# A change to a kernel

A Trainium2 kernel in raw Bass. Each change is traced through the code before it is run; then its result is given, and at the end why.

## The inputs

The reference program's inputs, by name, type and shape:

~~~text
x: float32 [32, 32, 256]
ctx_512: float32 [32, 257, 128]
L0_xattn_Wq: float32 [256, 256]
L0_xattn_bq: float32 [256]
L0_xattn_Wk: float32 [128, 256]
L0_xattn_bk: float32 [256]
L0_xattn_Wv: float32 [128, 256]
L0_xattn_bv: float32 [256]
L0_xattn_Wo: float32 [256, 256]
L0_xattn_bo: float32 [256]
L0_attn_gain: float32 []
L0_attn_w_q: float32 [256, 256]
L0_attn_w_k: float32 [256, 256]
L0_attn_w_v: float32 [256, 256]
L0_attn_w_o: float32 [256, 256]
L0_ffn_gate_w: float32 [8, 256]
L0_ffn_beta: float32 [8]
L0_ffn_gate_proj_w: float32 [8, 256, 512]
L0_ffn_up_proj_w: float32 [8, 256, 512]
L0_ffn_down_proj_w: float32 [8, 512, 256]
L0_ffn_shared_gate_w: float32 [1, 256, 512]
L0_ffn_shared_up_w: float32 [1, 256, 512]
L0_ffn_shared_down_w: float32 [1, 512, 256]
~~~

## The kernel

This version passes the check below. Parts that the changes do not touch are left out, as marked.

~~~python
import concourse.bass as bass
from concourse import mybir
from contextlib import ExitStack
F32 = mybir.dt.float32
F32R = mybir.dt.float32r
F16 = mybir.dt.float16
I32 = mybir.dt.int32
U32 = mybir.dt.uint32
ALU = mybir.AluOpType
ACT = mybir.ActivationFunctionType
AX = mybir.AxisListType
B, S, E = 32, 32, 256
LK, C = 257, 128
H, D = 16, 16
NE, M = 8, 512
P = 128
TOK = B * S
NT = TOK // P
SPT = P // S
G = 4
UW = 65
VP = 66
WW = 264
WD = WW + 16
TILES = (2 * TOK + NE * (P - 1)) // P
LN_EPS = 1e-5
MP_EPS = 1e-4
MP_MIX = 0.5 / (0.5 ** 2 + 0.5 ** 2) ** 0.5
ATT_SHIFT = -20.0
VW = S + 1
EARLY = 6
FAR = 16384.0
RW = E + 8
NR = 4
NV = 6
def perceiver_kernel(nc, a, out, xs_dram):
    ctx = ExitStack()
    with ctx:
        def sb(name, shape, dt=F32, stack=ctx):
            return stack.enter_context(nc.sbuf_tensor(name, shape, dt))
        def sem(name):
            return ctx.enter_context(nc.semaphore(name))
        quad = ctx.enter_context(nc.psum_tensor("quad", [P, 4, 512], F32))
        bank = [quad[:, i, :] for i in range(4)] + [ctx.enter_context(nc.psum_tensor(f"bank{i}", [P, 512], F32)) for i in range(4, 8)]
        ident = sb("ident", [P, P])
        ident16 = sb("ident16", [P, P], F16)
        head_mask = sb("head_mask", [P, 8, 16])
        tri = sb("tri", [P, P])
        far_f = [sb(f"far_f{i}", [P, P]) for i in range(2)]
        far = [sb(f"far{i}", [P, P], F16) for i in range(2)]
        ones = sb("ones", [P, P])
        iota_i = sb("iota_i", [P, 32], I32)
# ... lines 53 to 55 left out
        x = sb("x", [P, NT, E])
        xrows = sb("xrows", [P, NT, RW])
        xn = xrows[:, :, 0:E]
        pad_row = sb("pad_row", [P, RW])
        xnT = sb("xnT", [P, 2, TOK])
        acc = sb("acc", [P, NT, E])
# ... lines 62 to 109 left out
        wdn = sb("wdn", [P, NE, 4, E], F32, sc)
        xrow = [sb(f"xrow{i}", [P, RW], F32, sc) for i in range(NR)]
        ghit = [sb(f"ghit{i}", [P, 2], F32, sc) for i in range(2)]
        gsel = [sb(f"gsel{i}", [P, 1], F32, sc) for i in range(NR)]
# ... lines 114 to 127 left out
        before = sb("before", [P, NE, NT + 1], F32, sc)
# ... lines 129 to 144 left out
        def s_(names):
            return [sem(n) for n in names.split()]
        ld_x, ld_w, ld_m, ld_b, ld_s, ld_e, ld_d, xs_pad = s_("ld_x ld_w ld_m ld_b ld_s ld_e ld_d xs_pad")
        ld_x0, ld_q, ld_k, ld_v, ld_g = s_("ld_x0 ld_q ld_k ld_v ld_g")
        ld_c = s_("ld_c0 ld_c1")
        pool_k, pool_c, dve_c, act_c = s_("pool_k pool_c dve_c act_c")
# ... lines 151 to 155 left out
        ln1_stat, ln1_dev = s_("ln1_stat ln1_dev")
        w4_sq, w4_rt, w4_n, w4_ps, w4_ok = s_("w4_sq w4_rt w4_n w4_ps w4_ok")
        LNT_ps, lnt_out, Q_ps, q_out, qm_ok = s_("LNT_ps lnt_out Q_ps q_out qm_ok")
        K0_ps, K1_ps, k0_out, k1_out, V_ps, v_his, v_los = s_("K0_ps K1_ps k0_out k1_out V_ps v_his v_los")
        S_ps, mx, exps, p_his, p_los, p_last = s_("S_ps mx exps p_his p_los p_last")
        U_ps, u_out = s_("U_ps u_out")
        turned = s_("turned0 turned1 turned2")
        ud = s_("ud0 ud1 ud2 ud3")
        VL_ps, vl_out, cat_ok, CC_ps, cc_out, WO_ps, x2_ok, x2_st, BO_ps, bo_ok = s_("VL_ps vl_out cat_ok CC_ps cc_out WO_ps x2_ok x2_st BO_ps bo_ok")
        eps_ok, w4_dev, den_ok = s_("eps_ok w4_dev den_ok")
        QK_ps, qk_out, sq_ok, ss_ok, rt_ok, VT_ps, vt_out = s_("QK_ps qk_out sq_ok ss_ok rt_ok VT_ps vt_out")
        qn_ok, SB_ps, exb, far_ok, OB_ps, o_out, W2_ps, x3_ok = s_("qn_ok SB_ps exb far_ok OB_ps o_out W2_ps x3_ok")
        LG_ps, both_ok, RK_ps, gl_ok, ge_ok, te_ok, slot_ok, scat = s_("LG_ps both_ok RK_ps gl_ok ge_ok te_ok slot_ok scat")
        row_in = s_("row_in0 row_in1 row_in2 row_in3")
# ... lines 170 to 172 left out
        N_BIAS = 3
        x_rows = a["x"].rearrange("b s e -> (b s) e").rearrange("(t p) e -> p t e", p=P)
        out_rows = out[0:TOK, :].rearrange("(t p) e -> p t e", p=P)
        def diag(t):
            return wide[t % 2][:, :].rearrange("p (h c) -> p h c", h=4)[:, :, 0:4 * UW].rearrange("p h (g c) -> p g h c", c=UW)[:, :, :, 0:D]
        def sums(t):
            rows = wide[t % 2][:, 0:4 * WW].rearrange("p (h c) -> p h c", h=4)
            return rows[:, :, 0:4 * UW].rearrange("p h (g c) -> p g h c", c=UW)[:, :, :, UW - 1], rows[:, :, 4 * UW:WW].rearrange("p h g -> p g h")
        def wait(eng, s, v):
            if not isinstance(v, int) or v > 0:
                eng.wait_ge(s, v)
        def heads(v):
            return v.rearrange("p (h d) -> p h d", d=D)
        def pair(p):
            return slice(2 * p * P, (2 * p + 2) * P)
        def qk_bank(t):
            return bank[t % 3] if t < EARLY else bank[7 if t == EARLY else 6]
        def vt_bank(p):
            return bank[3 if p < EARLY // 2 else 7]
        with nc.Block() as block:
            @block.sync
            def _(sp):
                def context(g):
                    sp.dma_start(cT[g % 2][:, :, :], a["ctxT"][g]).then_inc(ld_c[g % 2], 16)
# ... lines 197 to 209 left out
                def turn(n):
                    wait(sp, U_ps, n - 2)
                    for h in range(2):
                        sp.wait_ge(p_los, 2 * n + h + 1)
                        sp.dma_start(pT[n % 3][:, h, :, :], p16[n % 2][:, h, :, :, :].rearrange("p a g k -> p (a g k)"),
                                     transpose=True).then_inc(turned[n % 3], 16)
                turn(0)
                for n in range(B):
                    t, j = divmod(n, 4)
                    if n + 1 < B:
                        turn(n + 1)
                    if j == 0:
                        wait(sp, cat_ok, t - 1)
                    sp.wait_ge(u_out, n + 1)
                    sp.wait_ge(p_last, n + 1)
                    for h in range(4):
                        sp.dma_start(wide[t % 2][32 * j:32 * j + 32, h * WW:(h + 1) * WW], un[j][32 * h:32 * h + 32, :]).then_inc(ud[j], 16)
                    if j == 1 and t + 2 < NT:
                        sp.wait_ge(V_ps, 4 * t + 4)
                        context(t + 2)
                    if n == 3:
                        sp.wait_ge(pool_k, 3)
                        sp.dma_start(xs_dram.rearrange("(j p) e -> p j e", p=P),
                                     pad_row[:, :].rearrange("p (a e) -> p a e", a=1).to_broadcast([P, TILES, RW])).then_inc(xs_pad, 16)
                sp.wait_ge(WO_ps, NT)
                sp.dma_start(sgu[:, 0, :, :], a["L0_ffn_shared_gate_w"].rearrange("a (k p) m -> p (a k) m", p=P)).then_inc(ld_s, 16)
                sp.dma_start(sgu[:, 1, :, :], a["L0_ffn_shared_up_w"].rearrange("a (k p) m -> p (a k) m", p=P)).then_inc(ld_s, 16)
                sp.dma_start(sdn[:, :, :], a["L0_ffn_shared_down_w"].rearrange("a (k p) n -> p (a k) n", p=P)).then_inc(ld_s, 16)
                for e in range(NE):
                    sp.dma_start(wgu[:, e, 0, :, :], a["L0_ffn_gate_proj_w"][e].rearrange("(k p) m -> p k m", p=P)).then_inc(ld_e, 16)
                    sp.dma_start(wgu[:, e, 1, :, :], a["L0_ffn_up_proj_w"][e].rearrange("(k p) m -> p k m", p=P)).then_inc(ld_e, 16)
                sp.wait_ge(W2_ps, NT)
                for e in range(NE):
                    sp.dma_start(wdn[:, e, :, :], a["L0_ffn_down_proj_w"][e].rearrange("(k p) n -> p k n", p=P)).then_inc(ld_d, 16)
                def rows_in(n):
                    sp.dma_start(xrow[n % NR][:, :], xs_dram[n * P:(n + 1) * P, :]).then_inc(row_in[n % NR], 16)
                for t in range(NT):
                    sp.wait_ge(y_out, t + 1)
                    sp.dma_start(out_rows[:, t, :], acc[:, t, :]).then_inc(stored, 16)
                    if t == NT // 2:
                        sp.wait_ge(scat, 16 * 2 * NT)
                        for n in range(NR):
                            rows_in(n)
                for n in range(NR, TILES):
                    sp.wait_ge(XT_ps, n - NR + 1)
                    sp.wait_ge(g_hit, n - NR + 1)
                    sp.wait_ge(added, 16 * (n - NR + 1))
                    rows_in(n)
                sp.wait_ge(added, 16 * TILES)
                sp.wait_ge(stored, 16 * NT)
            @block.gpsimd
            def _(pool):
                links = [0]
                def link(ins):
                    links[0] += 1
                    ins.then_inc(pool_c, 1)
                    pool.wait_ge(pool_c, links[0])
                link(pool.memset(ident[:, :], 0.0))
                pool.affine_select(out=ident[:, :], in_=ident[:, :], compare_op=ALU.not_equal, fill=1.0,
                                   base=0, pattern=[[-1, P]], channel_multiplier=1).then_inc(id_ok, 1)
                pool.memset(eps_ln[:, :], LN_EPS).then_inc(eps_ok, 1)
                link(pool.memset(head_mask[:, :, :], 1.0))
                link(pool.affine_select(out=head_mask[:, :, :], in_=head_mask[:, :, :], compare_op=ALU.is_ge, fill=0.0,
                                        base=0, pattern=[[-16, 8], [0, 16]], channel_multiplier=1))
                link(pool.affine_select(out=head_mask[:, :, :], in_=head_mask[:, :, :], compare_op=ALU.is_ge, fill=0.0,
                                        base=15, pattern=[[16, 8], [0, 16]], channel_multiplier=-1))
                pool.tensor_tensor(out=mask4[:, :], in0=head_mask[:, 0:4, 0], in1=head_mask[:, 4:8, 0], op=ALU.add).then_inc(mask_ok, 1)
                for i in range(NV):
# ... lines 278 to 281 left out
                pool.memset(vT[:, :, :, S:VW], 1.0).then_inc(vt_ones, 1)
                link(pool.affine_select(out=tri[:, :], in_=tri[:, :], compare_op=ALU.is_ge, fill=0.0,
                                        base=-1, pattern=[[1, P]], channel_multiplier=-1))
                pool.iota(iota_i[:, :], pattern=[[1, 32]], base=0, channel_multiplier=0).then_inc(pool_k, 1)
                pool.dma_start(bo[:, :], a["L0_xattn_bo"].partition_broadcast(P)).then_inc(ld_b, 16)
                pool.dma_start(beta[:, :], a["L0_ffn_beta"].partition_broadcast(P)).then_inc(ld_b, 16)
                pool.dma_start(gain[:, :], a["L0_attn_gain"].partition_broadcast(P)).then_inc(ld_b, 16)
                link(pool.memset(xrows[:, :, E:RW], 0.0))
                pool.iota(xrows[:, :, E:E + 1].bitcast(I32), pattern=[[P, NT], [0, 1]], base=0, channel_multiplier=1).then_inc(pool_k, 1)
                link(pool.memset(pad_row[:, :], 0.0))
                pool.iota(pad_row[:, E:E + 1].bitcast(I32), pattern=[[1, 1]], base=TOK, channel_multiplier=1).then_inc(pool_k, 1)
                def masked_q(t):
                    pool.wait_ge(q_out, t + 1)
                    wait(pool, S_ps, 8 * (t - 1))
                    for f in range(2):
                        pool.tensor_tensor(out=qm[t % 2][:, f, :, :, :],
                                           in0=q_sb[t % 2][:, f, :].rearrange("p (b a q) -> p b a q", a=1, q=S).to_broadcast([P, 4, 4, S]),
                                           in1=mask4[:, :].rearrange("p (a h b) -> p a h b", a=1, b=1).to_broadcast([P, 4, 4, S]),
                                           op=ALU.mult).then_inc(qm_ok, 1)
                def split(n, h):
                    h2 = slice(2 * h, 2 * h + 2)
                    pool.wait_ge(exps, 4 * n + 2 * h + 2)
                    if h == 0 and n >= 2:
                        pool.wait_ge(turned[(n - 2) % 3], 32 * ((n - 2) // 3 + 1))
                    pool.tensor_scalar(out=p16[n % 2][:, h, 0, :, :], in0=prob[n % 4][:, h2, 0:256], scalar1=1.0, scalar2=0.0,
                                       op0=ALU.mult, op1=ALU.add).then_inc(p_his, 1)
                    pool.wait_ge(p_his, 2 * n + h + 1)
                    pool.tensor_tensor(out=p16[n % 2][:, h, 1, :, :], in0=prob[n % 4][:, h2, 0:256], in1=p16[n % 2][:, h, 0, :, :],
                                       op=ALU.subtract).then_inc(p_los, 1)
                def bias(t):
                    pool.wait_ge(ln_rows, t + 1)
                    pool.tensor_tensor(out=x[:, t, :], in0=x[:, t, :], in1=bo_f[:, :], op=ALU.add).then_inc(res_bias, 1)
                pool.wait_ge(mask_ok, 1)
                masked_q(0)
                for n in range(B):
                    t, j = divmod(n, 4)
                    split(n, 0)
                    split(n, 1)
                    wait(pool, ud[j], 64 * t)
                    pool.tensor_copy(un[j][:, 4 * UW:WW], prob[n % 4][:, :, 256:257].rearrange("p g a -> p (g a)")).then_inc(p_last, 1)
                    if j == 0 and t < NT - 1:
                        masked_q(t + 1)
                    if n == 1:
                        pool.wait_ge(ld_g, 32)
                        pool.tensor_copy(clb[:, :, :], clT[:, :].rearrange("p (b a) -> p b a", a=1).to_broadcast([P, B, S])).then_inc(cl_ok, 1)
                    if n == 2:
                        pool.wait_ge(w4_rt, 1)
                        for w in range(4):
                            for o in range(2):
                                pool.tensor_scalar(out=wraw[:, w, o, :], in0=wraw[:, w, o, :], scalar1=wsc[:, w, o:o + 1], scalar2=1.0,
                                                   op0=ALU.mult, op1=ALU.mult).then_inc(w4_n, 1)
                    if n in (4, 5):
                        i = n - 4
                        link(pool.memset(far_f[i][:, :], 0.0))
                        for b in range(4):
                            link(pool.affine_select(out=far_f[i][:, :].rearrange("p (n k) -> p n k", n=8), in_=far_f[i][:, :].rearrange("p (n k) -> p n k", n=8),
                                                    compare_op=ALU.not_equal, fill=(1.0, FAR)[i], base=-S * b, pattern=[[-1, 8], [0, 16]],
                                                    channel_multiplier=1))
                            link(pool.affine_select(out=far_f[i][:, :], in_=far_f[i][:, :], compare_op=ALU.not_equal, fill=(1.0, -FAR)[i],
                                                    base=-(S * b + 8), pattern=[[0, P]], channel_multiplier=1))
                        pool.tensor_copy(far[i][:, :], far_f[i][:, :]).then_inc(far_ok, 1)
                    if n == 3:
                        pool.wait_ge(bo_ok, 1)
                        bias(0)
                        bias(1)
                    if j == 1 and 1 <= t and t + 1 < NT:
                        bias(t + 1)
                pool.wait_ge(slot_ok, 1)
                pool.wait_ge(xs_pad, 16)
                pool.wait_ge(info_ok, 1)
                for t in range(NT):
                    for r in range(2):
                        pool.indirect_dma_start(xs_dram, bass.IndirectOffsetOnAxis(ap=sl_i[:, r, t:t + 1], axis=0),
                                                xrows[:, t, :], None).then_inc(scat, 16)
                pool.wait_ge(stored, 16 * NT)
                for n in range(TILES):
                    pool.wait_ge(y_out, NT + n + 1)
                    wait(pool, added, 16 * n)
# ... lines 360 to 362 left out
            def _(act):
                def copy(o, i):
                    return act.activation(o, i, ACT.Copy)
                def deviation(done, signal, i):
                    tiles = slice(0, EARLY) if i == 0 else slice(EARLY, NT)
                    act.wait_ge(done, i + 1)
                    act.activation(ln_rs[:, tiles], ln_mv[:, tiles, 1], ACT.Sqrt, bias=eps_ln[:, 0:1]).then_inc(signal, 1)
                def n2_out_(p):
                    act.wait_ge(N2_ps, p + 1)
                    copy(xnT[:, :, pair(p)], bank[6][:, :].rearrange("p (k n) -> p k n", k=2)).then_inc(n2_out, 1)
                def n3_out_(p):
                    act.wait_ge(N3_ps, p + 1)
                    copy(xnT[:, :, pair(p)], bank[2 + p % 2][:, :].rearrange("p (k n) -> p k n", k=2)).then_inc(n3_out, 1)
                def qk_out_(t):
                    act.wait_ge(QK_ps, t + 1)
                    wait(act, ss_ok, t - 1)
                    act.activation(sq[t % 2][:, :], qk_bank(t)[:, :], ACT.Square).then_inc(sq_ok, 1)
                    copy(qk[:, t, :], qk_bank(t)[:, :]).then_inc(qk_out, 1)
                def vt_out_(p):
                    act.wait_ge(VT_ps, p + 1)
                    copy(vT[:, :, 8 * p:8 * p + 8, 0:S], vt_bank(p)[:, :].rearrange("p (h b s) -> p h b s", h=2, b=8)).then_inc(vt_out, 1)
                def root(g):
                    act.wait_ge(ss_ok, 4 * g + 4)
                    act.activation(rn[:, 4 * g:4 * g + 4, :], ss[:, 4 * g:4 * g + 4, :], ACT.Sqrt).then_inc(rt_ok, 1)
                def weights_(t):
                    act.wait_ge(SB_ps, t + 1)
                    if t == 0:
                        act.wait_ge(p_los, 2 * B)
                        act.wait_ge(p_last, B)
                    elif t >= 4:
                        act.wait_ge(OB_ps, t - 3)
                    act.activation(prob[t % 4][:, :, 0:256], quad[:, :, 0:256], ACT.Exp, bias=shift_c[:, 0:1]).then_inc(exb, 1)
                def first_norm(i, tiles):
                    act.wait_ge(ln1_stat, i + 1)
                    act.activation(ln_rs[:, tiles], ln_mv[:, tiles, 1], ACT.Sqrt, bias=eps_ln[:, 0:1]).then_inc(ln1_dev, 1)
                def k_out(m, f):
                    act.wait_ge((K0_ps, K1_ps)[f], m + 1)
                    wait(act, S_ps, 2 * (m - 3) + f + 1)
                    act.activation(kT[m % 3][:, f, :], bank[6 + f][:, 0:LK], ACT.Identity, bias=bqkv[:, 1, f:f + 1]).then_inc((k0_out, k1_out)[f], 1)
                def v_hi_(m):
                    act.wait_ge(V_ps, m + 1)
                    wait(act, U_ps, m - NV + 1)
                    copy(v_hi[m % NV][:, :, :, 0:64].rearrange("p t g d -> p (t g) d"), bank[5][:, :].rearrange("p (n d) -> p n d", d=64)).then_inc(v_his, 1)
                def lnt_out_(t):
                    act.wait_ge(LNT_ps, t + 1)
                    copy(xnT[:, :, t * P:(t + 1) * P], bank[4][:, 0:2 * P].rearrange("p (k n) -> p k n", k=2)).then_inc(lnt_out, 1)
                def cc_out_(t):
                    act.wait_ge(CC_ps, t + 1)
                    copy(ccT[t % 2][:, :, :], bank[4][:, 0:2 * P].rearrange("p (k n) -> p k n", k=2)).then_inc(cc_out, 1)
                def exp_(m, h):
                    act.wait_ge(mx, 2 * m + h + 1)
                    if h == 0:
                        wait(act, p_los, 2 * (m - 3))
                        wait(act, p_last, m - 3)
                    for g in (2 * h, 2 * h + 1):
                        act.activation(prob[m % 4][:, g, :], quad[:, g, 0:LK], ACT.Exp, bias=negmax[m % 4][:, g:g + 1]).then_inc(exps, 1)
                def u_out_(n):
                    act.wait_ge(U_ps, n + 1)
                    wait(act, ud[n % 4], 64 * (n // 4))
                    copy(un[n % 4][:, 0:4 * UW], bank[7][:, 0:4 * UW]).then_inc(u_out, 1)
# ... lines 423 to 445 left out
                exp_(2, 1)
                for n in range(B - 3):
                    t, j = divmod(n, 4)
                    exp_(n + 3, 0)
                    if n + 4 < B:
                        k_out(n + 4, 0)
                    if t >= 1 and j == 3:
                        cc_out_(t - 1)
                    if n + 4 < B:
                        k_out(n + 4, 1)
                    exp_(n + 3, 1)
                    if n + 4 < B:
                        v_hi_(n + 4)
                    if j == 1 and t + 2 < NT:
                        lnt_out_(t + 2)
                    if n == 0:
                        act.wait_ge(ld_m, 64)
                    if n in (0, 1):
                        for w in (2 * n, 2 * n + 1):
                            for o in range(2):
                                act.activation(wsq[:, w, o, :], wraw[:, w, o, :], ACT.Square, accum_out=wss[:, w, o:o + 1]).then_inc(w4_sq, 1)
                    if n == 1:
                        act.wait_ge(w4_sq, 8)
                        act.activation(wsc[:, :, :], wss[:, :, :], ACT.Sqrt).then_inc(w4_dev, 1)
                    if t in (1, 2) and j in (0, 3):
                        i = 2 * (t - 1) + j // 3
                        act.wait_ge(w4_ps, i + 1)
                        copy(w4T[:, i % 2, 2 * (i // 2):2 * (i // 2) + 2, :], bank[4][:, :].rearrange("p (w o) -> p w o", w=2)).then_inc(w4_ok, 1)
                    u_out_(n)
                deviation(n2_stat, n2_dev, 0)
                u_out_(B - 3)
                n2_out_(0)
                cc_out_(NT - 2)
                u_out_(B - 2)
                qk_out_(0)
                n2_out_(1)
                qk_out_(1)
                vt_out_(0)
                u_out_(B - 1)
                qk_out_(2)
                n2_out_(2)
# ... lines 487 to 512 left out
                def silu(q):
                    s = q % 2
                    act.wait_ge(G_ps, q + 1)
                    wait(act, hid_ok, q - 1)
                    act.activation(sg[s][:, :], bank[2 * s][:, :], ACT.Silu).then_inc(silu_ok, 1)
                def hidden(q):
                    act.wait_ge(HT_ps, q + 1)
                    wait(act, Y_ps, q - 1)
                    copy(hT[q % 2][:, :, :], bank[5][:, :].rearrange("p (k n) -> p k n", k=4)).then_inc(ht_out, 1)
# ... lines 522 to 526 left out
                silu(NT)
                for q in range(NT, NT + TILES):
                    if q + 1 < NT + TILES:
                        silu(q + 1)
                    hidden(q)
            @block.vector
            def _(dve):
                links = [0]
                def link(ins):
                    links[0] += 1
                    ins.then_inc(dve_c, 1)
                    dve.wait_ge(dve_c, links[0])
                def tt(o, i0, i1, op):
                    return dve.tensor_tensor(out=o, in0=i0, in1=i1, op=op)
                def first_stats(tiles):
                    for t in tiles:
                        last = dve.bn_stats(ln_st[:, t, :], x[:, t, :])
                    link(last)
                    for t in tiles:
                        last = dve.bn_aggr(ln_mv[:, t, :], ln_st[:, t, :])
                    last.then_inc(ln1_stat, 1)
                def first_norm(i, span):
                    dve.wait_ge(ln1_dev, i + 1)
                    link(dve.reciprocal(ln_rs[:, span], ln_rs[:, span]))
                def q_out_(t):
                    dve.wait_ge(Q_ps, t + 1)
                    wait(dve, qm_ok, 2 * (t - 1))
                    src = bank[4]
                    for f in range(2):
                        last = dve.tensor_scalar(out=q_sb[t % 2][:, f, :], in0=src[:, f * P:(f + 1) * P], scalar1=bqkv[:, 0, f:f + 1],
                                                 scalar2=float(D) ** -0.5, op0=ALU.add, op1=ALU.mult)
                    last.then_inc(q_out, 1)
                def v_lo_(m):
                    dve.wait_ge(v_his, m + 1)
                    tt(v_lo[m % NV][:, :, :, 0:64].rearrange("p t g d -> p (t g) d"), bank[5][:, :].rearrange("p (n d) -> p n d", d=64),
                       v_hi[m % NV][:, :, :, 0:64].rearrange("p t g d -> p (t g) d"), ALU.subtract).then_inc(v_los, 1)
                def max_(m, h):
                    dve.wait_ge(S_ps, 2 * m + h + 1)
                    dve.tensor_reduce(negmax[m % 4][:, 2 * h:2 * h + 2], quad[:, 2 * h:2 * h + 2, 0:LK], axis=AX.X, op=ALU.max,
                                      negate=True).then_inc(mx, 1)
                def sums_(t):
                    for j in range(4):
                        dve.wait_ge(ud[j], 64 * (t + 1))
                    total, plast = sums(t)
                    link(tt(den[t % 2][:, :, :], total, plast, ALU.add))
                    dve.reciprocal(den[t % 2][:, :, :], den[t % 2][:, :, :]).then_inc(den_ok, 1)
                def last_key(t):
                    dve.wait_ge(VL_ps, t + 1)
                    tt(cat[t % 2][:, :].rearrange("p (g h d) -> p g h d", g=G, h=4), bank[4][:, 0:E].rearrange("p (g h d) -> p g h d", g=G, h=4),
                       sums(t)[1].rearrange("p g (h a) -> p g h a", a=1).to_broadcast([P, G, 4, D]), ALU.mult).then_inc(vl_out, 1)
                def cat_(t):
                    c4 = cat[t % 2][:, :].rearrange("p (g h d) -> p g h d", g=G, h=4)
                    dve.wait_ge(vl_out, t + 1)
                    dve.wait_ge(den_ok, t + 1)
                    link(tt(c4, c4, diag(t), ALU.add))
                    tt(c4, c4, den[t % 2][:, :, :].rearrange("p g (h a) -> p g h a", a=1).to_broadcast([P, G, 4, D]), ALU.mult).then_inc(cat_ok, 1)
                def x2_(t):
                    dve.wait_ge(WO_ps, t + 1)
                    dve.wait_ge(res_bias, t + 1)
                    tt(x[:, t, :], x[:, t, :], bank[4][:, 0:E], ALU.add).then_inc(x2_ok, 1)
                def x2_stats(t):
                    dve.wait_ge(x2_ok, t + 1)
                    dve.bn_stats(ln_st[:, t, :], x[:, t, :]).then_inc(x2_st, 1)
                def first_rows(t):
                    dve.tensor_scalar(out=xn[:, t, :], in0=x[:, t, :], scalar1=ln_mv[:, t, 0:1], scalar2=ln_rs[:, t:t + 1],
                                      op0=ALU.subtract, op1=ALU.mult).then_inc(ln_rows, 1)
                def gather(i, signal):
                    tiles = range(EARLY) if i == 0 else range(EARLY, NT)
                    for t in tiles:
                        last = dve.bn_aggr(ln_mv[:, t, :], ln_st[:, t, :])
                    last.then_inc(signal, 1)
                def invert(i, signal):
                    tiles = slice(0, EARLY) if i == 0 else slice(EARLY, NT)
                    dve.wait_ge(signal, i + 1)
                    link(dve.reciprocal(ln_rs[:, tiles], ln_rs[:, tiles]))
                def norm_rows(t, signal):
                    dve.tensor_scalar(out=xn[:, t, :], in0=x[:, t, :], scalar1=ln_mv[:, t, 0:1], scalar2=ln_rs[:, t:t + 1],
                                      op0=ALU.subtract, op1=ALU.mult).then_inc(signal, 1)
                def ss_(t):
                    dve.wait_ge(sq_ok, t + 1)
                    dve.tensor_reduce(ss[:, t, :], sq[t % 2][:, :].rearrange("p (h d) -> p h d", d=D), axis=AX.X, op=ALU.add).then_inc(ss_ok, 1)
                def scales(g):
                    r = rn[:, 4 * g:4 * g + 4, :]
                    dve.wait_ge(rt_ok, g + 1)
                    link(dve.tensor_scalar(out=r, in0=r, scalar1=D ** -0.5, scalar2=MP_EPS, op0=ALU.mult, op1=ALU.add))
                    link(dve.reciprocal(r, r))
                    link(dve.scalar_tensor_tensor(out=rw[:, 4 * g:4 * g + 4, :], in0=r[:, :, 0:H], scalar=S ** -0.5, in1=r[:, :, H:2 * H],
                                                  op0=ALU.mult, op1=ALU.mult))
                def qn_(t):
                    dve.wait_ge(qk_out, t + 1)
                    tt(heads(qk[:, t, 0:E]), heads(qk[:, t, 0:E]), rw[:, t, :].rearrange("p (h a) -> p h a", a=1).to_broadcast([P, H, D]),
                       ALU.mult).then_inc(qn_ok, 1)
                def o_(t):
                    dve.wait_ge(OB_ps, t + 1)
                    blk = bank[5 - t % 2][:, 0:8 * VW].rearrange("p (n v) -> p n v", n=8)
                    link(dve.reciprocal(rden[t % 2][:, :], blk[:, :, S]))
                    tt(oT[:, :, t * P:(t + 1) * P].rearrange("p h (b s) -> p h b s", b=4), blk[:, :, 0:S].rearrange("p (h b) s -> p h b s", h=2),
                       rden[t % 2][:, :].rearrange("p (h b a) -> p h b a", h=2, a=1).to_broadcast([P, 2, 4, S]), ALU.mult).then_inc(o_out, 1)
                def x3_(t):
                    dve.wait_ge(W2_ps, t + 1)
                    link(tt(xn[:, t, :], xn[:, t, :], bank[6 + t % 2][:, 0:E], ALU.add))
                    dve.scalar_tensor_tensor(out=x[:, t, :], in0=xn[:, t, :], scalar=MP_MIX, in1=x[:, t, :], op0=ALU.mult,
                                             op1=ALU.add).then_inc(x3_ok, 1)
                def x3_stats(t):
                    dve.wait_ge(x3_ok, t + 1)
                    last = dve.bn_stats(ln_st[:, t, :], x[:, t, :])
                    if t in (EARLY - 1, NT - 1):
                        link(last)
# ... lines 635 to 657 left out
                for n in range(B - 3):
                    t, j = divmod(n, 4)
                    max_(n + 3, 0)
                    if t >= 1 and j == 2:
                        last_key(t - 1)
                    max_(n + 3, 1)
                    if t >= 2 and j == 0:
                        x2_(t - 2)
                    if n + 4 < B:
                        v_lo_(n + 4)
                    if j == 2 and t + 2 < NT:
                        q_out_(t + 2)
                    if j == 0 and t + 2 < NT:
                        first_rows(t + 2)
                    if n == 0:
                        dve.wait_ge(BO_ps, 1)
                        dve.wait_ge(ld_b, 16 * N_BIAS)
                        tt(bo_f[:, :], bank[4][:, 0:E], bo[:, :], ALU.add).then_inc(bo_ok, 1)
                    if n == 1:
                        dve.wait_ge(w4_dev, 1)
                        link(dve.tensor_scalar(out=wsc[:, :, :], in0=wsc[:, :, :], scalar1=E ** -0.5, scalar2=MP_EPS, op0=ALU.mult, op1=ALU.add))
                        link(dve.reciprocal(wsc[:, :, :], wsc[:, :, :]))
                        dve.tensor_scalar(out=wsc[:, :, :], in0=wsc[:, :, :], scalar1=gain[:, 0:1], scalar2=E ** -0.5, op0=ALU.mult,
                                          op1=ALU.mult).then_inc(w4_rt, 1)
                    if t >= 1 and j == 1:
                        sums_(t - 1)
                    if t >= 1 and j == 2:
                        cat_(t - 1)
                    if t >= 2 and j == 0:
                        x2_stats(t - 2)
                dve.wait_ge(x2_st, EARLY)
                gather(0, n2_stat)
                sums_(NT - 2)
                last_key(NT - 2)
# ... lines 692 to 762 left out
                norm_rows(7, n3_rows)
                dve.wait_ge(pool_k, 1)
                link(dve.tensor_copy(iota_f[:, :], iota_i[:, :]))
                dve.wait_ge(LG_ps, 1)
# ... lines 767 to 806 left out
                link(dve.tensor_scalar(out=gate[:, :, :], in0=gate[:, :, :], scalar1=1.0, scalar2=None, op0=ALU.add))
                dve.wait_ge(pool_k, 3)
                dve.tensor_copy(xrows[:, :, E + 1:E + 3], tidx[:, :, 0:2])
                dve.reciprocal(xrows[:, :, E + 3:E + 5].rearrange("p t r -> p r t"), gate[:, :, :]).then_inc(info_ok, 1)
                link(tt(cmpj[:, :, :], iota_f[:, 0:24].rearrange("p (j a) -> p j a", a=1).to_broadcast([P, 24, NE]),
                        tend[:, 1:NE + 1].rearrange("p (a e) -> p a e", a=1).to_broadcast([P, 24, NE]), ALU.is_ge))
                link(dve.tensor_reduce(te_f[:, :], cmpj[:, :, :], axis=AX.X, op=ALU.add))
                dve.tensor_scalar(out=te_i[:, :], in0=te_f[:, :], scalar1=float(NE - 1), scalar2=None, op0=ALU.min).then_inc(te_ok, 1)
                def up(q):
                    s = q % 2
                    dve.wait_ge(silu_ok, q + 1)
                    dve.wait_ge(GU_ps, q + 1)
                    wait(dve, HT_ps, q - 1)
                    tt(hid[s][:, :], sg[s][:, :], bank[2 * s + 1][:, :], ALU.mult).then_inc(hid_ok, 1)
                def xt_(k):
                    dve.wait_ge(XT_ps, k + 1)
                    row = xrow[k % NR]
                    dve.scalar_tensor_tensor(out=ghit[k % 2][:, :], in0=row[:, E + 1:E + 3], scalar=te_f[:, k:k + 1], in1=row[:, E + 3:E + 5],
                                             op0=ALU.is_equal, op1=ALU.mult).then_inc(g_hit, 1)
                    dve.tensor_copy(xT[k % 2][:, :, :], bank[4][:, 0:256].rearrange("p (k n) -> p k n", k=2)).then_inc(xt_out, 1)
                    dve.wait_ge(g_hit, k + 1)
                    dve.tensor_reduce(gsel[k % NR][:, :], ghit[k % 2][:, :], axis=AX.X, op=ALU.add).then_inc(g_sel, 1)
                def y_(q):
                    s = q % 2
                    dve.wait_ge(Y_ps, q + 1)
                    if q < NT:
                        tt(acc[:, q, :], x[:, q, :], bank[6 + s][:, 0:E], ALU.add).then_inc(y_out, 1)
                    else:
                        k = q - NT
                        wait(dve, added, 16 * (k - 1))
                        dve.wait_ge(g_sel, k + 1)
                        dve.tensor_scalar(out=yrow[s][:, :], in0=bank[6 + s][:, 0:E], scalar1=gsel[k % NR][:, 0:1], scalar2=None,
                                          op0=ALU.mult).then_inc(y_out, 1)
# ... lines 840 to 854 left out
            def _(pe):
                def mm(o, l, r, first=True, last=True):
                    return pe.matmul(o, l, r, start=first, stop=last)
                def k_(m, f):
                    if f == 0:
                        if m % 4 == 0:
                            pe.wait_ge(ld_c[m // 4 % 2], 16 * (m // 8 + 1))
                        wait(pe, k0_out, m)
                    elif m < 5:
                        wait(pe, k1_out, m)
                    else:
                        pe.wait_ge(u_out, m - 4)
                    mm(bank[6 + f][:, 0:LK], wk[:, f * P:(f + 1) * P], cT[m // 4 % 2][:, m % 4, :]).then_inc((K0_ps, K1_ps)[f], 1)
                def v_(m):
                    wait(pe, v_los, m)
                    for kt in range(2):
                        last = mm(bank[5][:, kt * E:(kt + 1) * E], cT[m // 4 % 2][:, m % 4, kt * P:(kt + 1) * P], wv[:, :])
                    last.then_inc(V_ps, 1)
                def s_(m, h):
                    t, j = divmod(m, 4)
                    pe.wait_ge((k0_out, k1_out)[h], m + 1)
                    if j == 0:
                        pe.wait_ge(qm_ok, 2 * t + h + 1)
                    if m > 0:
                        pe.wait_ge(exps, 4 * (m - 1) + 2 * h + 2)
                    for r in range(2):
                        rows = slice(64 * r, 64 * r + 64)
                        last = mm(quad[:, 2 * h + r, 0:LK], qm[t % 2][rows, h, j, :, :].rearrange("p h q -> p (h q)"), kT[m % 3][rows, h, :])
                    last.then_inc(S_ps, 1)
                def u_(n):
                    pe.wait_ge(turned[n % 3], 32 * (n // 3 + 1))
                    pe.wait_ge(v_los, n + 1)
                    pe.wait_ge(k1_out, min(n + 5, B))
                    wait(pe, u_out, n)
                    for g in range(G):
# ... lines 890 to 896 left out
                def lnt_(t):
                    pe.wait_ge(ln_rows, t + 1)
                    for f in range(2):
                        last = pe.transpose(bank[4][:, f * P:(f + 1) * P], xn[:, t, f * P:(f + 1) * P], ident[:, :])
                    last.then_inc(LNT_ps, 1)
                def q_(t):
                    pe.wait_ge(lnt_out, t + 1)
                    for f in range(2):
                        for k in range(2):
                            last = mm(bank[4][:, f * P:(f + 1) * P], wq[:, k, f * P:(f + 1) * P], xnT[:, k, t * P:(t + 1) * P], k == 0, k == 1)
                    last.then_inc(Q_ps, 1)
                def w4_(i):
                    half, k = divmod(i, 2)
                    pe.wait_ge(w4_n, 8)
                    for w in range(2):
                        for o in range(2):
                            last = pe.transpose(bank[4][:, w * E + o * P:w * E + (o + 1) * P], wraw[:, 2 * half + w, o, k * P:(k + 1) * P], ident[:, :])
                    last.then_inc(w4_ps, 1)
                def vl_(t):
                    pe.wait_ge(cl_ok, 1)
                    mm(bank[4][:, 0:E], clb[:, 4 * t:4 * t + 4, :].rearrange("f b s -> f (b s)"), wv[:, :]).then_inc(VL_ps, 1)
                def cc_(t):
                    pe.wait_ge(cat_ok, t + 1)
                    for f in range(2):
                        last = pe.transpose(bank[4][:, f * P:(f + 1) * P], cat[t % 2][:, f * P:(f + 1) * P], ident[:, :])
                    last.then_inc(CC_ps, 1)
                def wo_(t):
                    pe.wait_ge(cc_out, t + 1)
                    for k in range(2):
                        last = mm(bank[4][:, 0:E], ccT[t % 2][:, k, :], wo[:, k, :], k == 0, k == 1)
                    last.then_inc(WO_ps, 1)
                def inner(n):
                    t, j = divmod(n, 4)
                    if n == 0:
                        pe.wait_ge(q_out, 2)
                        pe.wait_ge(ld_w, 16)
                        for k in range(2):
                            last = mm(bank[4][:, 0:E], bqkv[:, 2, k:k + 1].to_broadcast([P, P]), wo[:, k, :], k == 0, k == 1)
                        last.then_inc(BO_ps, 1)
                    elif t >= 2 and j == 0:
                        pe.wait_ge(w4_ok, min(2 * (t - 1), 4))
                        wo_(t - 2)
                    elif t >= 1 and j == 2:
                        if t + 2 < NT:
                            pe.wait_ge(lnt_out, t + 3)
                        else:
                            pe.wait_ge(x2_ok, t - 1)
                        vl_(t - 1)
                    elif t >= 1 and j == 3:
                        pe.wait_ge(q_out, min(t + 3, NT))
                        pe.wait_ge(vl_out, t)
                        cc_(t - 1)
                def outer(n):
                    t, j = divmod(n, 4)
                    if j == 1 and t + 2 < NT:
                        if t == 0:
                            pe.wait_ge(bo_ok, 1)
                        elif t < 3:
                            pe.wait_ge(w4_ok, 2 * t - 1)
                        else:
                            pe.wait_ge(x2_ok, t - 1)
                        lnt_(t + 2)
                    elif j == 2 and t + 2 < NT:
                        wait(pe, vl_out, t)
                        q_(t + 2)
                    elif t in (1, 2) and j in (0, 3):
                        if j == 3:
                            pe.wait_ge(cc_out, t)
                        elif t == 1:
                            pe.wait_ge(q_out, 3)
                        else:
                            pe.wait_ge(x2_ok, 1)
                        w4_(2 * (t - 1) + j // 3)
                def transposed(dst, p):
                    for k in range(2):
                        for i in range(2):
                            last = pe.transpose(dst[:, (2 * k + i) * P:(2 * k + i + 1) * P], xn[:, 2 * p + i, k * P:(k + 1) * P], ident[:, :])
                    return last
                def n2_(p):
                    pe.wait_ge(n2_rows, 2 * p + 2)
                    if p == 0:
                        pe.wait_ge(v_los, B)
                    else:
                        pe.wait_ge(n2_out, p)
                    transposed(bank[6], p).then_inc(N2_ps, 1)
                def qk_(t):
                    pe.wait_ge(n2_out, t // 2 + 1)
                    if t < 3:
                        pe.wait_ge(exps, 4 * B)
                    elif t < EARLY:
                        pe.wait_ge(qk_out, t - 2)
                    for k in range(2):
                        last = mm(qk_bank(t)[:, :], xnT[:, k, t * P:(t + 1) * P], w4T[:, k, 0:2, :].rearrange("p w o -> p (w o)"), k == 0, k == 1)
                    last.then_inc(QK_ps, 1)
                def vt_(p):
                    if p == EARLY // 2:
                        pe.wait_ge(qk_out, EARLY + 1)
                    elif p > 0:
                        pe.wait_ge(vt_out, p)
                    for h in range(2):
                        for k in range(2):
                            last = mm(vt_bank(p)[:, h * 256:(h + 1) * 256], w4T[:, k, 2, h * P:(h + 1) * P], xnT[:, k, pair(p)], k == 0, k == 1)
                    last.then_inc(VT_ps, 1)
                def sb_(t):
                    pe.wait_ge(qn_ok, t + 1)
                    if t == 0:
                        pe.wait_ge(far_ok, 2)
                        pe.wait_ge(qk_out, EARLY)
                        pe.wait_ge(vt_out, EARLY // 2)
                    else:
                        pe.wait_ge(exb, t)
                    for h in range(2):
                        for b in range(4):
                            rows = slice(S * b, S * b + S)
                            mm(quad[:, b, h * P:(h + 1) * P], far[0][rows, :], far[1][rows, :], True, False)
                        for b in range(4):
                            rows = slice(S * b, S * b + S)
                            last = mm(quad[:, b, h * P:(h + 1) * P], qk[rows, t, E + h * P:E + (h + 1) * P], qk[rows, t, h * P:(h + 1) * P], False, True)
                    last.then_inc(SB_ps, 1)
                def ob_(t):
                    pe.wait_ge(vt_out, t // 2 + 1)
                    if t == 0:
                        pe.wait_ge(vt_ones, 1)
                        pe.wait_ge(v_los, B)
                    elif t == 1:
                        pe.wait_ge(x2_ok, NT)
                    else:
                        pe.wait_ge(o_out, t - 1)
# ... lines 1025 to 1030 left out
                def w2_(t):
                    pe.wait_ge(o_out, t + 1)
                    if t == 0:
                        pe.wait_ge(qk_out, NT)
                    elif t == 1:
                        pe.wait_ge(vt_out, NT // 2)
                    else:
                        pe.wait_ge(x3_ok, t - 1)
                    for k in range(2):
                        last = mm(bank[6 + t % 2][:, 0:E], oT[:, k, t * P:(t + 1) * P], w4T[:, k, 3, :], k == 0, k == 1)
                    last.then_inc(W2_ps, 1)
                def n3_(p):
                    pe.wait_ge(n3_rows, 2 * p + 2)
                    if p == 0:
                        pe.wait_ge(exb, NT)
                    elif p > 1:
                        pe.wait_ge(n3_out, p - 1)
                    transposed(bank[2 + p % 2], p).then_inc(N3_ps, 1)
                def lg_(t):
                    pe.wait_ge(n3_out, t // 2 + 1)
                    if t == 0:
                        pe.wait_ge(ld_g, 32)
                        pe.wait_ge(o_out, NT)
                    for k in range(2):
                        last = mm(bank[4][:, t * NE:(t + 1) * NE], xnT[:, k, t * P:(t + 1) * P], gwT[:, k, :], k == 0, k == 1)
                    if t == NT - 1:
                        last.then_inc(LG_ps, 1)
                te = {}
                def expert(k):
                    te[k] = pe.value_load(te_i[0:1, k:k + 1], min_val=0, max_val=NE - 1)
# ... lines 1061 to 1076 left out
                def hidden(q):
                    pe.wait_ge(hid_ok, q + 1)
                    wait(pe, ht_out, q)
                    for k in range(4):
                        last = pe.transpose(bank[5][:, k * P:(k + 1) * P], hid[q % 2][:, k * P:(k + 1) * P], ident[:, :])
                    last.then_inc(HT_ps, 1)
                def down(q):
                    s = q % 2
                    pe.wait_ge(ht_out, q + 1)
                    wait(pe, y_out, q - 1)
                    for k in range(4):
                        if q < NT:
                            r = sdn[:, k, :]
                        else:
                            r = wdn[:, bass.ds(te[q - NT], 1), k, :].rearrange("p a m -> p (a m)")
                        last = mm(bank[6 + s][:, 0:E], hT[s][:, k, :], r, k == 0, k == 3)
                    last.then_inc(Y_ps, 1)
                def rows(k):
                    pe.wait_ge(row_in[k % NR], (k // NR + 1) * 16)
                    wait(pe, xt_out, k)
                    for f in range(2):
                        last = pe.transpose(bank[4][:, f * P:(f + 1) * P], xrow[k % NR][:, f * P:(f + 1) * P], ident[:, :])
                    last.then_inc(XT_ps, 1)
# ... lines 1100 to 1117 left out
                s_(1, 1)
                pe.wait_ge(q_out, 1)
                lnt_(1)
                q_(1)
# ... lines 1122 to 1127 left out
                for n in range(B - 3):
# ... lines 1129 to 1137 left out
                    u_(n)
                pe.wait_ge(w4_ok, 4)
                inner(B - 2)
                u_(B - 3)
# ... lines 1142 to 1149 left out
                u_(B - 1)
                pe.wait_ge(x2_ok, NT - 1)
                vl_(NT - 1)
                qk_(2)
# ... lines 1154 to 1235 left out
_INS = ['x', 'L0_xattn_Wq', 'L0_xattn_Wk', 'L0_xattn_Wv', 'L0_xattn_Wo', 'L0_xattn_bo', 'L0_attn_gain', 'L0_attn_w_q', 'L0_attn_w_k', 'L0_attn_w_v', 'L0_attn_w_o',
        'L0_ffn_beta', 'L0_ffn_gate_proj_w', 'L0_ffn_up_proj_w', 'L0_ffn_down_proj_w',
        'L0_ffn_shared_gate_w', 'L0_ffn_shared_up_w', 'L0_ffn_shared_down_w']
def kernel(**inputs):
# ... lines 1240 to 1251 left out
    for name, v in given.items():
# ... lines 1253 to 1256 left out
        aps[name] = nc.dram_tensor(f"in_{name}", v.shape, _mybir.dt.from_np(v.dtype), kind="ExternalInput").ap()
    out = nc.dram_tensor("out_0", (TOK + P, E), F32, kind="ExternalOutput").ap()
    xs = nc.dram_tensor("routed_rows", [TILES * P, RW], F32).ap()
# ... lines 1260 to 1263 left out
~~~

## The check

Each version is built for the chip and then run in the instruction-level simulator with its race detector on. The run must end, and the outputs must be finite and agree with the reference within bounds. A version can fail by a data race, a semaphore race, a deadlock, NaN or inf, wrong values, a read of memory that it has not written, or a refusal by the build. The simulator fills memory that was never written with NaN and refuses most reads of bytes that still belong to an earlier tile.

## Change 1, to the kernel above

~~~diff
--- before.py
+++ after.py
@@ -33,6 +33,7 @@
 RW = E + 8
 NR = 4
 NV = 6
+W4T = 3
 def perceiver_kernel(nc, a, out, xs_dram):
     ctx = ExitStack()
     with ctx:
@@ -321,25 +322,15 @@
                     pool.tensor_copy(un[j][:, 4 * UW:WW], prob[n % 4][:, :, 256:257].rearrange("p g a -> p (g a)")).then_inc(p_last, 1)
                     if j == 0 and t < NT - 1:
                         masked_q(t + 1)
-                    if n == 1:
+                    if n == 3:
                         pool.wait_ge(ld_g, 32)
                         pool.tensor_copy(clb[:, :, :], clT[:, :].rearrange("p (b a) -> p b a", a=1).to_broadcast([P, B, S])).then_inc(cl_ok, 1)
-                    if n == 2:
+                    if n in (8, 9):
                         pool.wait_ge(w4_rt, 1)
-                        for w in range(4):
+                        for w in (2 * n - 16, 2 * n - 15):
                             for o in range(2):
                                 pool.tensor_scalar(out=wraw[:, w, o, :], in0=wraw[:, w, o, :], scalar1=wsc[:, w, o:o + 1], scalar2=1.0,
                                                    op0=ALU.mult, op1=ALU.mult).then_inc(w4_n, 1)
-                    if n in (4, 5):
-                        i = n - 4
-                        link(pool.memset(far_f[i][:, :], 0.0))
-                        for b in range(4):
-                            link(pool.affine_select(out=far_f[i][:, :].rearrange("p (n k) -> p n k", n=8), in_=far_f[i][:, :].rearrange("p (n k) -> p n k", n=8),
-                                                    compare_op=ALU.not_equal, fill=(1.0, FAR)[i], base=-S * b, pattern=[[-1, 8], [0, 16]],
-                                                    channel_multiplier=1))
-                            link(pool.affine_select(out=far_f[i][:, :], in_=far_f[i][:, :], compare_op=ALU.not_equal, fill=(1.0, -FAR)[i],
-                                                    base=-(S * b + 8), pattern=[[0, P]], channel_multiplier=1))
-                        pool.tensor_copy(far[i][:, :], far_f[i][:, :]).then_inc(far_ok, 1)
                     if n == 3:
                         pool.wait_ge(bo_ok, 1)
                         bias(0)
@@ -458,17 +449,17 @@
                         v_hi_(n + 4)
                     if j == 1 and t + 2 < NT:
                         lnt_out_(t + 2)
-                    if n == 0:
+                    if n == 3:
                         act.wait_ge(ld_m, 64)
-                    if n in (0, 1):
-                        for w in (2 * n, 2 * n + 1):
+                    if n in (3, 4):
+                        for w in (2 * n - 6, 2 * n - 5):
                             for o in range(2):
                                 act.activation(wsq[:, w, o, :], wraw[:, w, o, :], ACT.Square, accum_out=wss[:, w, o:o + 1]).then_inc(w4_sq, 1)
-                    if n == 1:
+                    if n == 4:
                         act.wait_ge(w4_sq, 8)
                         act.activation(wsc[:, :, :], wss[:, :, :], ACT.Sqrt).then_inc(w4_dev, 1)
-                    if t in (1, 2) and j in (0, 3):
-                        i = 2 * (t - 1) + j // 3
+                    if t in (W4T, W4T + 1) and j in (0, 3):
+                        i = 2 * (t - W4T) + j // 3
                         act.wait_ge(w4_ps, i + 1)
                         copy(w4T[:, i % 2, 2 * (i // 2):2 * (i // 2) + 2, :], bank[4][:, :].rearrange("p (w o) -> p w o", w=2)).then_inc(w4_ok, 1)
                     u_out_(n)
@@ -673,7 +664,7 @@
                         dve.wait_ge(BO_ps, 1)
                         dve.wait_ge(ld_b, 16 * N_BIAS)
                         tt(bo_f[:, :], bank[4][:, 0:E], bo[:, :], ALU.add).then_inc(bo_ok, 1)
-                    if n == 1:
+                    if n == 5:
                         dve.wait_ge(w4_dev, 1)
                         link(dve.tensor_scalar(out=wsc[:, :, :], in0=wsc[:, :, :], scalar1=E ** -0.5, scalar2=MP_EPS, op0=ALU.mult, op1=ALU.add))
                         link(dve.reciprocal(wsc[:, :, :], wsc[:, :, :]))
@@ -934,7 +925,8 @@
                             last = mm(bank[4][:, 0:E], bqkv[:, 2, k:k + 1].to_broadcast([P, P]), wo[:, k, :], k == 0, k == 1)
                         last.then_inc(BO_ps, 1)
                     elif t >= 2 and j == 0:
-                        pe.wait_ge(w4_ok, min(2 * (t - 1), 4))
+                        if t - 1 in (W4T, W4T + 1):
+                            pe.wait_ge(w4_ok, 2 * (t - W4T))
                         wo_(t - 2)
                     elif t >= 1 and j == 2:
                         if t + 2 < NT:
@@ -951,22 +943,22 @@
                     if j == 1 and t + 2 < NT:
                         if t == 0:
                             pe.wait_ge(bo_ok, 1)
-                        elif t < 3:
-                            pe.wait_ge(w4_ok, 2 * t - 1)
+                        elif t == 1:
+                            pe.wait_ge(q_out, 3)
+                        elif t in (W4T, W4T + 1):
+                            pe.wait_ge(w4_ok, 2 * (t - W4T) + 1)
                         else:
                             pe.wait_ge(x2_ok, t - 1)
                         lnt_(t + 2)
                     elif j == 2 and t + 2 < NT:
                         wait(pe, vl_out, t)
                         q_(t + 2)
-                    elif t in (1, 2) and j in (0, 3):
+                    elif t in (W4T, W4T + 1) and j in (0, 3):
                         if j == 3:
                             pe.wait_ge(cc_out, t)
-                        elif t == 1:
-                            pe.wait_ge(q_out, 3)
                         else:
-                            pe.wait_ge(x2_ok, 1)
-                        w4_(2 * (t - 1) + j // 3)
+                            pe.wait_ge(x2_ok, t - 1)
+                        w4_(2 * (t - W4T) + j // 3)
                 def transposed(dst, p):
                     for k in range(2):
                         for i in range(2):
~~~

### Trace

**Step 1. The diff, hunk by hunk.**
1. New constant `W4T = 3`; it differs in case from the buffer `w4T`.
2. Pool loop: the `clb` copy (`cl_ok`) moves from n == 1 to n == 3. The `wraw` scaling (`w4_n`) moves from n == 2 to n in (8, 9), two values of w each. The n in (4, 5) block is deleted; it wrote `far_f`, `far` and incremented `far_ok`.
3. ACT loop: the wait on `ld_m` goes to n == 3, the squares (`w4_sq`) to n 3 and 4, the root (`w4_dev`) to n == 4. The `w4T` copies out of bank 4 go to t in (3, 4).
4. DVE loop: the `wsc` chain (`w4_rt`) goes from n == 1 to n == 5.
5. PE `inner`: the `w4_ok` wait before `wo_` becomes conditional.
6. PE `outer`: the waits before `lnt_` and `w4_` are rearranged; `w4_` runs at t in (3, 4), on bank 4.

**Step 2. Indices of the moved work.** Pool: n = 8 gives w in (0, 1) and n = 9 gives (2, 3), with two o each, so `w4_n` ends at 8, the value in `pe.wait_ge(w4_n, 8)`. ACT: n = 3 gives w (0, 1), n = 4 gives (2, 3), so `w4_sq` reaches 8 before the root. PE and ACT both use i = 2*(t-3) + j//3, hence i = 0, 1, 2, 3 at n = 12, 15, 16, 19. Every count matches.

**Step 3. Can the scale chain block?** Pool at n = 8 waits on `w4_rt`, from DVE n = 5, which waits on `w4_dev`, from ACT n = 4. ACT at n = 4 runs `exp_(7, 0)`, which needs `p_los` 8 and `p_last` 4; Pool gives those at n = 3. DVE at n = 5 runs `max_(8, ·)`, which needs scores of 8 and so `exps` of 7, again from ACT n = 4. None of these needs Pool at n = 8. The chain moves forward. Its data is ordered too: ACT reads `wraw`, then signals `w4_sq`; the root waits for 8; DVE waits for `w4_dev`; Pool waits for `w4_rt` before overwriting `wraw`.

**Step 4. Is `clb` late?** The first reader is `vl_(0)` at n = 6, behind `pe.wait_ge(cl_ok, 1)`. Pool at n = 3 needs `exps` 16 and `ld_g` 32, neither of which depends on PE n = 6. This closes. `bias(0)` follows it in the same trip, and its `bo_ok` comes from DVE n = 0.

**Step 5. Bank 4, early trips.** Does each overwriting PE group wait for the reader before it?
- n = 1: `lnt_(2)` behind `bo_ok`. n = 2: `q_(2)` behind `lnt_out`.
- n = 4: no `w4_` now. n = 5: `lnt_(3)` behind `q_out` 3, the DVE read of Q(2).
- n = 6: `vl_(0)` behind `lnt_out` 4; `q_(3)` behind `vl_out` 1.
- n = 7: `cc_(0)` behind `q_out` 4 and `vl_out` 1. No `w4_` follows.
- n = 8: t-1 = 1 is not in (3, 4), so no `w4_ok` wait. The last use is CC(0), and `wo_(0)` waits for `cc_out` 1.
- n = 9: `lnt_(4)` takes the else arm, `x2_ok` 1, the read of WO(0).

The dropped waits belonged to w4 groups that no longer sit there.

**Step 6. Bank 4, middle and late trips.**
- n = 12: `wo_(1)` behind `cc_out` 2, then `w4_(0)` behind `x2_ok` 2. This needs `inner` before `outer`; the call lines are left out, but the passing code had the same dependence at n = 8, where `x2_ok` 1 comes from `wo_(0)` of that trip, so the reverse order would already have hung.
- n = 13: `lnt_(5)` behind `w4_ok` 1. n = 15: `cc_(2)`, then `w4_(1)` behind `cc_out` 3; ACT runs `cc_out_(2)` before its w4 copy in that trip.
- n = 16: `w4_ok` 2, `wo_(2)`, then `w4_(2)` behind `x2_ok` 3. n = 17: `lnt_(6)` behind `w4_ok` 3.
- n = 19: `w4_(3)` behind `cc_out` 4. n = 20: t-1 = 4, so `w4_ok` 4 before `wo_(3)`.
- n = 21: `lnt_(7)` behind `x2_ok` 4.

Each pair is separated by a semaphore from the engine that reads bank 4, which meets the Trainium skill's PSUM rule of guarding by bank. The later `pe.wait_ge(w4_ok, 4)` is met by ACT n = 19, before any `qk_`.

**Step 7. What did the deleted block supply?** It ended with
`pool.tensor_copy(far[i][:, :], far_f[i][:, :]).then_inc(far_ok, 1)`
for i = 0 and 1. It contained no wait that others rely on apart from its own links, and `link` counts are local to the Pool list, so `pool_c` stays consistent. Who else writes `far` or increments `far_ok`? The printed Pool, ACT, DVE and SP lines name neither again, and no added line in the diff does. The declarations `far_f`, `far` and the name `far_ok` stay.

**Step 8. Who still consumes it?** `sb_`, unchanged:
`if t == 0: pe.wait_ge(far_ok, 2)`
and then `mm(quad[:, b, h * P:(h + 1) * P], far[0][rows, :], far[1][rows, :], True, False)`. With the deletion `far_ok` stays at 0, so the wait for 2 is never met. Could an omitted region hold other increments? In the passing version the deleted pair brings exactly the 2 that is awaited. The printed code therefore leaves no supplier.

**Step 9. Is the wait reached, and what follows?** Steps 3 to 6 let the cross-attention loop finish, after which PE comes to `sb_(0)`. PE stops there, so `SB_ps` stays 0. ACT in `weights_(0)` waits for `SB_ps` 1, `ob_` and `w2_` never issue, and SP stays at `sp.wait_ge(W2_ps, NT)`. Because the wait precedes the matmul, the unwritten `far` bytes are never read, so a memory complaint does not come first.

**Step 10. Weighing.** The re-timed w4 and `clb` work closes on every pair traced. One fault remains and it holds on every schedule: `far_ok` has a waiter for 2 and no increment. The forecast is a hang with PE stopped at the start of the self-attention scores.

Verdict before the run: it deadlocks (chance of passing: 3 in 100).

### Result

The version deadlocked.

~~~text
DeadlockException: Deadlock detected!
simulate(): machine quiescent with 14 timeline(s) still parked — deadlock:
  Core 0: PE is stuck at I-4807 (EventSemaphore, just before kernel.py:848): far_ok (Sem194) is 0 and must be >= 2. Nothing found on this core adds to it.
  Core 0: ACT is stuck at I-1901 (EventSemaphore, just before kernel.py:385): SB_ps (Sem192) is 0 and must be >= 1. PE I-4823 (Matmult, kernel.py:848) would add 1, but comes 16 instructions after I-4807, where PE is stuck; 7 more instructions would add to it.
  Core 0: SP is stuck at I-457 (DMACopy, kernel.py:244): W2_ps (Sem197)
~~~

## Trying a fix

Steps 7 to 9 found this: PE is parked with `far_ok` 0 against 2, and ACT on `SB_ps` 0 against 1. SP's line on `W2_ps` is cut. The repair must restore both `far` tables and their increments; trips 4 and 5 keep the passing order.

~~~diff
--- before.py
+++ after.py
@@ -326,4 +326,14 @@
                         pool.wait_ge(ld_g, 32)
                         pool.tensor_copy(clb[:, :, :], clT[:, :].rearrange("p (b a) -> p b a", a=1).to_broadcast([P, B, S])).then_inc(cl_ok, 1)
+                    if n in (4, 5):
+                        i = n - 4
+                        link(pool.memset(far_f[i][:, :], 0.0))
+                        for b in range(4):
+                            link(pool.affine_select(out=far_f[i][:, :].rearrange("p (n k) -> p n k", n=8), in_=far_f[i][:, :].rearrange("p (n k) -> p n k", n=8),
+                                                    compare_op=ALU.not_equal, fill=(1.0, FAR)[i], base=-S * b, pattern=[[-1, 8], [0, 16]],
+                                                    channel_multiplier=1))
+                            link(pool.affine_select(out=far_f[i][:, :], in_=far_f[i][:, :], compare_op=ALU.not_equal, fill=(1.0, -FAR)[i],
+                                                    base=-(S * b + 8), pattern=[[0, P]], channel_multiplier=1))
+                        pool.tensor_copy(far[i][:, :], far_f[i][:, :]).then_inc(far_ok, 1)
                     if n in (8, 9):
                         pool.wait_ge(w4_rt, 1)
~~~

The two Pool copies bring `far_ok` to 2 and fill both matmul operands before `sb_(0)` reads them. The block waits only on its own links, so it adds no cross-engine cycle, and it allocates nothing. The remaining risk is a fault in the re-timed w4 work or in a left-out line that the hang hid; the printed bank 4 waits close, so this weighs little. Chance of passing: 93 in 100.

The patched version passed the check.

The run confirms that the restored Pool block ends the deadlock and that the re-timed `w4` and `clb` work passes with it in the simulator; the patched version was not run on a chip. The patch cures the fault and gives up only the deletion of the block. Later Pool trips before `sb_(0)`, such as 10 and 11, would supply `far_ok` as well, but no run tested them.

## Why change 1 failed

The deciding rule comes from the code and the message: a wait needs enough increments to reach its value. Before the change, the last line of the Pool block ran once for each i and so met the wait in `sb_`, which also ordered the writes of `far` before the matmuls.

The Trainium skill's hang page lists unsatisfiable semaphore waits as a usual cause of kernel hangs, so a chip would hang too (not run). Without the wait, PE would read `far` with no writer.

The trace in hindsight. The forecast was right, and by the real cause. Steps 7 and 8 decided it, and step 9 named the stops of PE, ACT and SP. The message settles the doubt in step 8 about suppliers in left-out lines: nothing found on the core adds to `far_ok`. The order of `inner` and `outer` in step 6 rested on left-out call lines and an inference from the earlier placement. The patched version keeps all the retimed `w4` and `clb` work, which supports steps 2 to 6 in the simulator.

To carry over. When a change deletes or moves a block on one engine, list every semaphore it increments and every buffer it writes, and find for each remaining wait and read a supplier that still comes before it.
